# A change to a kernel

A Trainium2 kernel in Tile. Each change is traced through the code before it is run; then its result is given, and at the end why.

## The inputs

From the reference program:

~~~python
kernel_name = 'mk_xattn_ffn_d2_seqx_r4_0a30f8'
~~~

The reference program's inputs, by name, type and shape:

~~~text
x: float32 [16, 112, 256]
ctx_1024: float32 [16, 375, 256]
mask_BxS_bk1: bool [16, 112]
L0_xattn_Wq: float32 [256, 1024]
L0_xattn_Wk: float32 [256, 1024]
L0_xattn_Wv: float32 [256, 1024]
L0_xattn_Wo: float32 [1024, 256]
L0_xattn_bo: float32 [256]
L0_ffn_gate_w: float32 [2, 256]
L0_ffn_w1: float32 [2, 256, 1024]
L0_ffn_b1: float32 [2, 1024]
L0_ffn_w2: float32 [2, 1024, 256]
L0_ffn_b2: float32 [2, 256]
L0_ffn_sw1: float32 [256, 1024]
L0_ffn_sb1: float32 [1024]
L0_ffn_sw2: float32 [1024, 256]
L0_ffn_sb2: float32 [256]
L1_ffn_weight_int8: int8 [256, 256]
L1_ffn_weight_scale: float32 [256, 1]
L1_ffn_bias: float32 [256]
~~~

## The kernel

This version passes the check below. Parts that the changes do not touch are left out, as marked.

~~~python
from collections import deque
from contextlib import ExitStack
import concourse.bass as bass
import concourse.tile as tile
from concourse import bass_isa, mybir
from concourse._compat import with_exitstack
from concourse.masks import make_identity
F32 = mybir.dt.float32
I32 = mybir.dt.int32
BF16 = mybir.dt.bfloat16
I8 = mybir.dt.int8
U8 = mybir.dt.uint8
# ... lines 13 to 15 left out
PSUM = bass.MemoryType.PSUM
P = 128
B, S, D = 16, 112, 256
SK = 375
KC, NKC = 125, 3
# ... lines 21 to 23 left out
DC = D // P
MC = INNER // P
FC = HID // P
GB = 2
NG = B // GB
GT = GB * S
# ... lines 30 to 33 left out
ESCALE = D ** -0.5
ROUND = 1.5 * 2.0**23
UN = 4
UD = INNER // UN
UH = H // UN
QB = S // 4
KB = (SK + 31) // 32
KP = (P, P, SK - 2 * P)
WARM = 4
POOL_PLACES = 7
SORTED = ((0, 8, 128), (8, 12, 112))
NSORT = SORTED[-1][1]
@with_exitstack
def tile_kernel(
    ctx: ExitStack,
# ... lines 49 to 54 stand in the diff
    wv,
    wo,
    bo,
    gate_wt,
    w1,
    b1_t,
    w2,
    b2_t,
    b2_rows,
    sb2_row,
    sw1,
    sb1_t,
    sw2,
    sb2_t,
    wi8_t,
    wscale,
    bias,
    out,
):
    nc = tc.nc
    ctx.enter_context(tc.manual_schedule())
    wpool = ctx.enter_context(tc.tile_pool(name="weights", bufs=1))
    const = ctx.enter_context(tc.tile_pool(name="const", bufs=1))
    ctxp = ctx.enter_context(tc.tile_pool(name="ctx", bufs=3))
    tmp = ctx.enter_context(tc.tile_pool(name="tmp", bufs=2))
    small = ctx.enter_context(tc.tile_pool(name="small", bufs=4))
    first_att = ExitStack()
    awpool = first_att.enter_context(tc.tile_pool(name="att_weights", bufs=1))
    act = first_att.enter_context(tc.tile_pool(name="act", bufs=2))
    dram = ctx.enter_context(tc.tile_pool(name="dram", bufs=1, space=bass.MemoryType.DRAM))
    ps_sc = ctx.enter_context(tc.tile_pool(name="ps_sc", bufs=2, space=PSUM))
    ps_gen = ctx.enter_context(tc.tile_pool(name="ps_gen", bufs=4, space=PSUM))
    def gen(name):
# ... lines 88 to 134 stand in the diff
        act.tile([P, GB * P], F32, tag=f"qT{i}", name=f"qT{i}", bufs=1) for i in range(MC)
    ]
    p_places = [
        act.tile([P, KB * 32], F32, tag=f"p{i}", name=f"p{i}", bufs=1) for i in range(2 * UH - 2)
    ]
    for t in qT_places:
        nc.vector.memset(t, 0.0)
    for t in p_places:
        nc.vector.memset(t[:, SK:], 0.0)
    pi = gen("pi")
    for _ in range(WARM):
        nc.tensor.matmul(pi[:, :SK], idle[:, :P], idle, start=True, stop=True)
    ident = const.tile([P, P], F32, tag="ident", name="ident")
# ... lines 148 to 156 stand in the diff
    negb = const.tile([S, B], F32, tag="negb", name="negb")
    wi_sb = const.tile([P, DC, D], BF16, tag="wi", name="wi")
    def late_constants():
        nc.vector.tensor_tensor(b2sum, b2_sb[:, 0, :], b2_sb[:, 1, :], ALU.add)
        nc.vector.tensor_tensor(b2sum, b2sum, sb2_sb, ALU.add)
        nc.vector.tensor_scalar(negb, mask_sb.bitcast(U8), 1.0, NEG_BIG, ALU.subtract, ALU.mult)
        nc.vector.tensor_copy(wi_sb, wi8_sb.bitcast(I8))
        nc.vector.tensor_tensor(b1_more, b1_sb[:, 1, :], b1_sb[:, 0, :], ALU.subtract)
    b1_more = const.tile([P, FC], F32, tag="b1_more", name="b1_more")
    chains = {}
    places = [0]
    def step(key):
        c = chains[key]
        said = c["steps"].popleft()()
        c["from"] = places[0] + (said if isinstance(said, int) else 0)
        if not c["steps"]:
            del chains[key]
    def pump(count):
        for _ in range(count):
            places[0] += 1
            for key, c in chains.items():
                if c["from"] <= places[0]:
                    step(key)
                    break
    def finish(key):
        while key in chains:
            step(key)
    def chain(key, steps):
        chains[key] = {"steps": deque(steps), "from": 0}
    normed = {}
    def norm(bs, name):
        n = len(bs)
        mv = small.tile([S, n, 2], F32, tag=f"mv{n}", name=f"mv_{name}_{bs[0]}")
        v = small.tile([S, n], F32, tag=f"var{n}", name=f"var_{name}_{bs[0]}")
        y = small.tile([S, n], F32, tag=f"rs_y{n}", name=f"y_{name}_{bs[0]}")
        steps = []
        for i, b in enumerate(bs):
            st = small.tile([S, 6], F32, tag="bn", name=f"bn_{name}_{b}")
            steps.append(lambda st=st, b=b: nc.vector.bn_stats(st, xs[b]))
            steps.append(lambda st=st, i=i: nc.vector.bn_aggr(mv[:, i, :], st))
        def root():
            nc.gpsimd.tensor_scalar(v, mv[:, :, 1], EPS_LN, None, ALU.add)
            nc.gpsimd.tensor_tensor(y, v, half[:, :n], ALU.pow)
            return POOL_PLACES
        steps.append(root)
        def rows(b, i):
# ... lines 203 to 209 stand in the diff
            normed[name, b] = xn
        return steps + [lambda b=b, i=i: rows(b, i) for i, b in enumerate(bs)]
    def transposed(dst, src, name):
        pt = gen(f"pt_{name}")
        for c in range(DC):
            nc.tensor.transpose(
# ... lines 216 to 245 stand in the diff
            nc.tensor.matmul(
                pk[:, :SK],
                wk_sb[:, dc, m * P : (m + 1) * P],
                ctxT[b][:, dc, :],
                start=(dc == 0),
                stop=(dc == DC - 1),
            )
        t = act.tile([P, SK], F32, tag="kT", name=f"kT_{b}_{m}", bufs=2)
        if on_act:
            nc.scalar.copy(t, pk[:, :SK])
        else:
            nc.vector.tensor_copy(t, pk[:, :SK])
        kT[b, m] = t
    def make_v(b, k, cs):
        if cs[0] == 0:
            vv[b, k] = act.tile([P, NKC, UD], F32, tag="v", name=f"v_{b}_{k}", bufs=1)
        pv = gen(f"pv_{b}_{k}_{cs[0]}")
        for n, c in enumerate(cs):
            for dc in range(DC):
                nc.tensor.matmul(
                    pv[: KP[c], n * UD : (n + 1) * UD],
                    ctxT[b][:, dc, c * P : c * P + KP[c]],
                    wv_sb[:, dc, k * UD : (k + 1) * UD],
                    start=(dc == 0),
                    stop=(dc == DC - 1),
                )
        n, kp = len(cs), KP[cs[0]]
        to = vv[b, k][:kp, cs[0] : cs[0] + n, :]
        of = pv[:kp, : n * UD].rearrange("p (c n) -> p c n", c=n)
        if cs[0] == 0:
            nc.scalar.copy(to, of)
        else:
            nc.vector.tensor_copy(to, of)
# ... lines 279 to 290 stand in the diff
            xT0[g] = act.tile([P, DC, GT], F32, tag="xT0", name=f"xT0_{g}", bufs=1)
        transposed(
            xT0[g][:, :, i * S : (i + 1) * S], normed["l0", g * GB + i], f"x0_{g}_{i}"
        )
    def make_q(g, m):
        pq = gen(f"pq_{g}_{m}")
        for dc in range(DC):
            nc.tensor.matmul(
                pq[:, :GT],
                wq_sb[:, dc, m * P : (m + 1) * P],
                xT0[g][:, dc, :],
                start=(dc == 0),
                stop=(dc == DC - 1),
            )
        t = qT_places[(g * MC + m) % len(qT_places)]
        to = t.rearrange("p (a q) -> p a q", q=32)[:, :, :QB]
        of = pq[:, :GT].rearrange("p (a q) -> p a q", q=QB)
# ... lines 308 to 311 left out
        qT[g, m] = t
    probs, pTs, oT = {}, {}, {}
    soft = {}
    def scores(u):
        b, k = divmod(u, UN)
        g, i = divmod(b, GB)
        for j2 in range(2):
            m = 2 * k + j2
            sc = ps_sc.tile([P, 2, 512], F32, tag="sc", name=f"sc_{b}_{m}")
            for j in range(2):
                r = slice(j * DH, (j + 1) * DH)
                nc.tensor.matmul(
                    sc[:, j, :SK],
                    qT[g, m][r, i * P : (i + 1) * P],
                    kT[b, m][r, :],
# ... lines 327 to 329 left out
            nmax = small.tile([P, 2], F32, tag="nmax", name=f"nmax_{b}_{m}")
            nc.vector.tensor_reduce(nmax, sc[:, :, :SK], AX.X, ALU.max, negate=True)
            soft[u, j2] = (sc, nmax)
        probs[u] = []
    def exps(u, j2):
        sc, nmax = soft.pop((u, j2))
        den = small.tile([P, 2], F32, tag="den", name=f"den_{u}_{j2}")
        for j in range(2):
            p = p_places[(u * UH + 2 * j2 + j) % len(p_places)]
            nc.scalar.activation(
                p[:, :SK], sc[:, j, :SK], AF.Exp, bias=nmax[:, j : j + 1], accum_out=den[:, j : j + 1]
            )
            probs[u].append(p)
        soft[u, j2] = den
    def divide(u, j2):
        den = soft.pop((u, j2))
        rden = small.tile([P, 2], F32, tag="rden", name=f"rden_{u}_{j2}")
        nc.vector.reciprocal(rden, den)
        for j in range(2):
            p = probs[u][2 * j2 + j][:, :SK]
            nc.gpsimd.tensor_scalar(p, p, rden[:, j : j + 1], None, ALU.mult)
    def probs_T(p, name, on_act, pool, tag, bufs):
        pt = gen(f"pp_{name}")
        for c in range(NKC):
            nc.tensor.transpose(
                pt[:KC, c * S : (c + 1) * S], p[:, c * KC : (c + 1) * KC], ident[:S, :S]
            )
        t = pool.tile([KC, NKC * S], F32, tag=tag, name=f"pT_{name}", bufs=bufs)
        if on_act:
            nc.scalar.copy(t, pt[:KC, : NKC * S])
        else:
            nc.vector.tensor_copy(t, pt[:KC, : NKC * S])
# ... lines 362 to 370 left out
    def unit_move(u):
        pT = act.tile([P, NKC, 4, UH * 32], F32, tag="pT", name=f"pT_{u}")
        of = blocked.pop(u).rearrange("p (c m) q -> p c m q", m=4)
# ... lines 374 to 381 left out
    def unit_stay(pT, of):
        for i in range(4):
            r = slice(i * 32, (i + 1) * 32)
            nc.scalar.copy(pT[r, :, i, :], of[r, :, i, :])
    def weighted(u):
        b, k = divmod(u, UN)
        if k == 0:
            oT[b] = act.tile([P, MC, S], F32, tag="oT", name=f"oT_{b}", bufs=1)
        pa = gen(f"pa_{b}_{k}")
        pT = pTs.pop(u)
        for j2 in range(2):
            for c in range(NKC):
                for j in range(2):
                    h = 2 * j2 + j
                    nc.tensor.matmul(
# ... lines 397 to 399 left out
                        vv[b, k][: KP[c], c, h * DH : (h + 1) * DH],
                        pT[: KP[c], c, :, h * 32 : h * 32 + QB],
                        start=(c == 0),
                        stop=(c == NKC - 1),
# ... lines 404 to 408 left out
    ffn_in, masked, fin = {}, {}, []
    def attention_out(b):
        po = gen(f"po_{b}")
        for m in range(MC):
            nc.tensor.matmul(
                po[:S, :D], oT[b][:, m, :], big["wo"][:, m, :], start=(m == 0), stop=(m == MC - 1)
            )
        nc.vector.tensor_tensor(xs[b], po[:S, :D], xs[b], ALU.add)
        chain(("l1", b), norm([b], "l1"))
    def ffn_turn(b):
        g, i = divmod(b, GB)
        if i == 0:
            last = g == NG - 1
            pool = fin[0] if last else tmp
            ffn_in[g] = [
                pool.tile([P, DC, GT], F32, tag=f"ffn_x{k}", name=f"ffn_x{k}_{g}", bufs=1)
                for k in range(1 if b < NSORT else 2)
# ... lines 426 to 428 left out
    def gate_scores(b):
        g, i = divmod(b, GB)
        sl = slice(i * S, (i + 1) * S)
        pg = gen(f"pg_{b}")
        for dc in range(DC):
            nc.tensor.matmul(
                pg[:S, :2],
                ffn_in[g][0][:, dc, sl],
# ... lines 437 to 443 left out
    def gate(b):
        gs = gate_scores(b)
        to = small.tile([S, 1], F32, tag="second", name=f"second_{b}")
        nc.vector.tensor_tensor(to, gs[:, 1:2], gs[:, 0:1], ALU.is_gt)
        m1 = tmp.tile([P, D], F32, tag="row", name=f"m1_{b}", bufs=4)[:S]
        nc.gpsimd.tensor_scalar(m1, normed["l1", b], to, None, ALU.mult)
        masked[b] = m1
    def ffn_turn_masked(b):
        g, i = divmod(b, GB)
        transposed(ffn_in[g][1][:, :, i * S : (i + 1) * S], masked[b], f"m1_{b}")
    def sort_gate(b):
        s = sort_of[b]
        gs = gate_scores(b)
        nc.vector.tensor_tensor(second[:, b : b + 1], gs[:, 1:2], gs[:, 0:1], ALU.is_gt)
        if b == s.first:
            nc.vector.tensor_copy(seconds[:, b : b + 1], second[:, b : b + 1])
        else:
            nc.vector.tensor_tensor(
                seconds[:, b : b + 1], seconds[:, b - 1 : b], second[:, b : b + 1], ALU.add
            )
    def sort_place(b):
        s = sort_of[b]
        i = b - s.first
        pr = gen(f"pr_{b}")
        nc.tensor.matmul(
            pr[:S, 0:1], before, second[:, b : b + 1], start=True, stop=(i == 0)
        )
        if i:
            nc.tensor.matmul(
                pr[:S, 0:1], ones[:S, :S], seconds[:, b - 1 : b], start=False, stop=True
            )
        n = small.tile([S, 1], F32, tag="number", name=f"number_{b}")
        nc.vector.scalar_tensor_tensor(
            n, s.mirror[:, i : i + 1], second[:, b : b + 1], s.number[:, i : i + 1], ALU.mult, ALU.add
        )
        nc.vector.tensor_tensor(place[:, b : b + 1], n, pr[:S, 0:1], ALU.subtract)
    def sort_put(b):
        nc.gpsimd.indirect_dma_start(
            sort_of[b].x,
            bass.IndirectOffsetOnAxis(ap=place[:, b : b + 1], axis=0),
# ... lines 484 to 486 left out
    def sort_counts(s):
        pn = gen(f"pn_{s.first}")
        b = s.last - 1
        nc.tensor.matmul(pn[:, 0:1], ones[:S, :], seconds[:, b : b + 1], start=True, stop=True)
        n = small.tile([P, 1], F32, tag="count", name=f"count_{s.first}")
        nc.vector.tensor_copy(n, pn[:, 0:1])
        nc.vector.tensor_scalar(s.which, s.bound, n, None, ALU.is_le)
        nc.vector.tensor_copy(s.index, s.which[0:1, :])
    crow = const.tile([S, 2, D], F32, tag="crow", name="crow")
    def constant_rows():
        rb = small.tile([P, 2, FC], F32, tag="rb", name="rb", bufs=1)
        nc.vector.tensor_scalar(rb, b1_sb, 0.0, None, ALU.max)
        acc = [tmp.tile([P, D], F32, tag="row", name=f"crow{e}", bufs=4) for e in range(2)]
        steps = []
        for f in range(FC):
            for e in range(2):
                w = expert_w[e][1][:, f, :]
                if f == 0:
                    steps.append(
# ... lines 506 to 509 left out
                else:
                    steps.append(
                        lambda e=e, w=w, f=f: nc.vector.scalar_tensor_tensor(
                            acc[e], w, rb[:, e, f : f + 1], acc[e], ALU.mult, ALU.add
                        )
                    )
        steps.append(lambda: nc.vector.tensor_tensor(acc[0], acc[0], acc[1], ALU.subtract))
        steps.append(lambda: nc.vector.tensor_tensor(acc[1][:3], acc[1][:3], b2r_sb, ALU.add))
        constant_rows_acc.append(acc)
        chain("crow", steps)
    constant_rows_acc = []
    def constant_rows_end():
        finish("crow")
        acc = constant_rows_acc.pop()
        pr = gen("pr_c")
        for j, e in enumerate((1, 0)):
            nc.tensor.matmul(
                pr[:S, j * D : (j + 1) * D], ones[:, :S], acc[e], start=True, stop=True
            )
        nc.vector.tensor_copy(crow, pr[:S, : 2 * D].rearrange("p (j d) -> p j d", j=2))
    expert_w = {}
    def load_expert(key, e, part, dma=nc.sync):
        if part == 0:
            t = wpool.tile([P, DC, HID], F32, tag="ew1", name=f"ew1_{key}", bufs=2)
            expert_w[key] = [t, None]
            src = w1
        else:
            t = wpool.tile([P, FC, D], F32, tag="ew2", name=f"ew2_{key}", bufs=2)
# ... lines 538 to 546 stand in the diff
        if part == 0:
            slot_e[s, i] = nc.sync.value_load(s.index[0:1, i : i + 1], min_val=0, max_val=1)
        load_expert((s.first, i), slot_e[s, i], part)
    def slot_rows(s, i):
        t = tmp.tile([P, D], F32, tag="row", name=f"row_{s.first}_{i}", bufs=4)
        nc.sync.dma_start(out=t[: s.slot], in_=s.x[i * s.slot : (i + 1) * s.slot, :])
        slot_of[s, i] = t
    def slot_turn(s, i):
        t = slot_of.pop((s, i))
        n = s.slot
        pt = gen(f"pt_s{s.first}_{i}")
        for c in range(DC):
            nc.tensor.transpose(
                pt[:, c * n : (c + 1) * n], t[:n, c * P : (c + 1) * P], ident[:n, :n]
            )
        xT = tmp.tile([P, DC, P], F32, tag="slot_x", name=f"slot_x{s.first}_{i}", bufs=1)
        nc.scalar.copy(xT[:, :, :n], pt[:, : DC * n].rearrange("p (c s) -> p c s", c=DC))
        b1 = small.tile([P, FC], F32, tag="slot_b1", name=f"slot_b1_{s.first}_{i}", bufs=2)
        nc.vector.scalar_tensor_tensor(
            b1, b1_more, s.which[:, i : i + 1], b1_sb[:, 0, :], ALU.mult, ALU.add
        )
        slot_of[s, i] = (xT, b1)
    class Rows:
        def __init__(self, name, src, parts, wa, ba, wb):
            self.name, self.src, self.parts, self.wa, self.ba, self.wb = name, src, parts, wa, ba, wb
            self.n = src[0].shape[-1] if isinstance(src, list) else src.shape[-1]
            self.acc = ps_sc.tile([P, 2, 512], F32, tag="sc", name=f"acc_{name}")
        def second_layer(self, f, hT):
            n = self.n // self.parts
            for i in range(self.parts):
                nc.tensor.matmul(
                    self.acc[:n, i, :D],
# ... lines 579 to 583 left out
        def run(self):
            behind = deque()
            for f in range(FC):
                ph = gen(f"ph_{self.name}_{f}")
                for dc in range(DC):
                    nc.tensor.matmul(
                        ph[:, : self.n],
                        self.wa[:, dc, f * P : (f + 1) * P],
                        self.src[:, dc, :],
# ... lines 593 to 595 left out
                hT = tmp.tile([P, GT], F32, tag="hT", name=f"hT_{self.name}_{f}", bufs=3)
                to, ba = hT[:, : self.n], self.ba[:, f : f + 1]
                if f % 2:
                    nc.vector.tensor_scalar(to, ph[:, : self.n], ba, 0.0, ALU.add, ALU.max)
                else:
                    nc.scalar.activation(to, ph[:, : self.n], AF.Relu, bias=ba)
                pump(1 + f % 2)
                behind.append((f, hT))
# ... lines 604 to 608 left out
    def shared(g):
        acc = Rows(f"sh{g}", ffn_in[g][0], GB, big["sw1"], sb1_sb, big["sw2"]).run()
        sl = xall[:, g * GB : (g + 1) * GB, :]
        nc.vector.tensor_tensor(sl, acc[:S, :, :D], sl, ALU.add)
        for i in range(GB):
            b = g * GB + i
            nc.gpsimd.tensor_tensor(xs[b], xs[b], crow[:, 0, :], ALU.add)
    def slot_run(s, i):
        xT, b1 = slot_of.pop((s, i))
        wa, wb = expert_w.pop((s.first, i))
        acc = Rows(f"sl{s.first}_{i}", xT[:, :, : s.slot], 1, wa, b1, wb).run()
        y = tmp.tile([P, D], F32, tag="row", name=f"yrow_{s.first}_{i}", bufs=4)
        nc.vector.tensor_copy(y[: s.slot], acc[: s.slot, 0, :D])
        slot_of[s, i] = y
    def slot_store(s, i):
        y = slot_of.pop((s, i))
        nc.sync.dma_start(out=s.y[i * s.slot : (i + 1) * s.slot, :], in_=y[: s.slot])
    got = {}
    def sort_get(b):
        t = tmp.tile([P, D], F32, tag="row", name=f"got_{b}", bufs=4)[:S]
        nc.gpsimd.indirect_dma_start(
            t, None, sort_of[b].y, bass.IndirectOffsetOnAxis(ap=place[:, b : b + 1], axis=0)
        )
        got[b] = t
    def sort_add(b):
        t = got.pop(b)
        steps = [
            lambda: nc.vector.scalar_tensor_tensor(
                t, crow[:, 1, :], second[:, b : b + 1], t, ALU.mult, ALU.add
            ),
            lambda: nc.vector.tensor_tensor(xs[b], xs[b], t, ALU.add),
        ]
        chain(("l2", b), steps + norm([b], "l2"))
    class Experts:
        def __init__(self, g):
            self.g, self.n, self.before = g, 0, None
            self.acc = None
            xT, m1T = ffn_in[g]
            self.steps = []
            for k, (src, wa, ba, wb) in enumerate(
                (
                    (xT, big["sw1"], sb1_sb, big["sw2"]),
                    (m1T, expert_w["last", 1][0], b1_sb[:, 1, :], expert_w["last", 1][1]),
                    (xT, expert_w["last", 0][0], b1_sb[:, 0, :], expert_w["last", 0][1]),
                )
            ):
                self.steps += [(k, f, src, wa, ba, wb) for f in range(FC)]
        def second_layer(self, n, hT):
            _, f, _, _, _, wb = self.steps[n]
            for dc in range(DC):
                nc.tensor.matmul(
# ... lines 660 to 663 left out
                    stop=(n == len(self.steps) - 1),
                )
        def run(self, count):
# ... lines 667 to 669 left out
            for _ in range(count):
                n = self.n
                if n == len(self.steps):
                    return
                k, f, src, wa, ba, wb = self.steps[n]
# ... lines 675 to 677 left out
                ph = gen(f"ph_{g}_{n}")
                for dc in range(DC):
                    nc.tensor.matmul(
                        ph[:, :GT],
                        wa[:, dc, f * P : (f + 1) * P],
                        src[:, dc, :],
# ... lines 684 to 686 left out
                hT = tmp.tile([P, GT], F32, tag="hT", name=f"hT_{g}_{n}", bufs=3)
                if n % 2:
                    nc.vector.tensor_scalar(hT, ph[:, :GT], ba[:, f : f + 1], 0.0, ALU.add, ALU.max)
                else:
                    nc.scalar.activation(hT, ph[:, :GT], AF.Relu, bias=ba[:, f : f + 1])
                pump(1 + n % 2)
                if self.before is not None:
                    self.second_layer(n - 1, self.before)
                self.before = hT
                self.n += 1
        def end(self):
            g = self.g
            self.second_layer(len(self.steps) - 1, self.before)
            yT = []
            for dc in range(DC):
                t = tmp.tile([P, GT], F32, tag="hT", name=f"yT_{g}_{dc}", bufs=3)
                nc.scalar.activation(t, self.acc[:, dc, :GT], AF.Identity, bias=b2sum[:, dc : dc + 1])
                yT.append(t)
            self.yT = yT
        def add(self):
            g, yT = self.g, self.yT
            for i in range(GB):
                b = g * GB + i
                py = gen(f"py_{b}")
                for dc in range(DC):
                    nc.tensor.transpose(
                        py[:S, dc * P : (dc + 1) * P], yT[dc][:, i * S : (i + 1) * S], ident
                    )
                nc.vector.tensor_tensor(xs[b], py[:S, :D], xs[b], ALU.add)
            for i in range(GB):
                chain(("l2", g * GB + i), norm([g * GB + i], "l2"))
    xT2, es, rdens, aT = {}, {}, {}, {}
    def second_1(b):
        xT2[b] = tmp.tile([P, DC, S], F32, tag="xT2", name=f"xT2_{b}", bufs=1)
        finish(("l2", b))
        transposed(xT2[b], normed["l2", b], f"x2_{b}")
    def second_2(b):
        pe = gen(f"pe_{b}")
        for dc in range(DC):
            nc.tensor.matmul(
                pe[:S, :SK], xT2[b][:, dc, :], ctxT2[b][:, dc, :], start=(dc == 0), stop=(dc == DC - 1)
            )
        e = tmp.tile([S, SK], F32, tag="e", name=f"e_{b}", bufs=1)
        nc.vector.tensor_scalar(e, pe[:S, :SK], ESCALE, negb[:, b : b + 1], ALU.mult, ALU.add)
# ... lines 731 to 733 left out
        nc.scalar.activation(e, e, AF.Exp, bias=nmax, accum_out=den)
        rdens[b] = den
        es[b] = e
    def second_3(b):
        aT[b] = probs_T(es[b], f"l2_{b}", b % 2 == 0, tmp, "aT", 1)
    def second_4(b):
        pa = gen(f"pa2_{b}")
        for c in range(NKC):
            nc.tensor.matmul(
                pa[:S, :D],
                aT[b][:, c * S : (c + 1) * S],
                ctx_nat[b][:, c, :],
                start=(c == 0),
                stop=(c == NKC - 1),
# ... lines 748 to 750 left out
        nc.vector.scalar_tensor_tensor(xs[b], pa[:S, :D], rden, xs[b], ALU.mult, ALU.add)
    amax = const.tile([S, B], F32, tag="amax", name="amax")
    x3T = []
    def third_norm(bs):
        chain(("l3", bs[0]), norm(bs, "l3"))
    def third(bs):
        finish(("l3", bs[0]))
        for b in bs:
            if b < NSORT:
                t = tmp.tile([P, DC, S], F32, tag="x3s", name=f"x3s_{b}", bufs=1)
# ... lines 761 to 763 left out
                transposed(x3T[0][:, b, :, :], normed["l3", b], f"x3_{b}")
        for b in bs:
            nc.vector.tensor_reduce(
                amax[:, b : b + 1], normed["l3", b], AX.X, ALU.max, apply_absolute_value=True
            )
            nc.gpsimd.tensor_tensor(xs[b], xs[b], bias_bc, ALU.add)
    q_norm(0, True)
    class Sorted:
        def __init__(self, first, last, slot):
            self.first, self.last, self.slot = first, last, slot
            self.tokens = (last - first) * S
            assert self.tokens % slot == 0
            self.slots = self.tokens // slot + 1
            rows = self.slots * slot
# ... lines 778 to 832 stand in the diff
    def at(u, f, *a):
        extra[u].append((f, a))
    def mid(u, f, *a):
# ... lines 836 to 847 stand in the diff
        at(u0 + UN + 3, ffn_turn, b)
        if b < NSORT:
            mid(u0 + UN + 4, sort_gate, b)
            at(u0 + UN + 4, sort_place, b)
            at(u0 + UN + 5, sort_put, b)
# ... lines 853 to 859 stand in the diff
        for i in range(GB):
            mid(g * GU + 4, q_turn, g + 1, i)
        for k in range(UN):
            for m in (2 * k, 2 * k + 1):
                at((g + 1) * GU - UN + k, make_q, g + 1, m)
# ... lines 865 to 873 stand in the diff
        at(4 + e, load_expert, e, e, 1, nc.scalar)
    at(7, constant_rows)
    mid(9, constant_rows_end)
    experts = {}
    blocks = set()
    for g in range(NSORT // GB):
        u = (g + 1) * GU + UN
        at(u, shared, g)
        blocks.add(u)
    for s in sorts:
        u = s.last * UN + UN
        at(u, sort_counts, s)
        u += 2
        for i in range(s.slots):
            mid(u + i - (i < 2), slot_weights, s, i, 0)
            at(u + i - (i < 2), slot_weights, s, i, 1)
            mid(u + i, slot_rows, s, i)
            mid(u + i + 1, slot_turn, s, i)
            at(u + i + 1, slot_run, s, i)
            blocks.add(u + i + 1)
# ... lines 894 to 903 stand in the diff
            at(u + 1, second_4, b)
            at(u + 1, third_norm, [b])
            mid(u + 3, third, [b])
# ... lines 907 to 919 stand in the diff
        nb, nk = divmod(u + 1, UN)
        vb, vk = divmod(u - 2, UN)
        has_s = u < NU
        has_k = u + 1 < NU
        has_t = 0 <= u - 1 < NU
        has_v = 0 <= u - 2 < NU
        has_w = 0 <= u - 3 < NU
        after_block = u - 1 in blocks
        if has_w and after_block:
            weighted(u - 3)
        if has_t:
            unit_T(u - 1, 0)
            unit_T(u - 1, 1)
        if has_s:
            scores(u)
            exps(u, 0)
            exps(u, 1)
        if has_w and not after_block:
            weighted(u - 3)
        if has_t:
            unit_T(u - 1, 2)
            unit_T(u - 1, 3)
            stay = unit_move(u - 1)
# ... lines 943 to 950 stand in the diff
        if has_v:
            make_v(vb, vk, (0, 1))
        pump(4)
        for f, a in middle[u]:
            f(*a)
        if has_s:
            divide(u, 1)
        if work:
            work()
        pump(4)
        if has_k:
# ... lines 962 to 967 stand in the diff
            pump(2)
    g6, g7 = NG - 2, NG - 1
    for u in range(NU):
        unit(u)
    first = Experts(g6)
    first.run(2)
    for u in range(NU, NU + 3):
        unit(u, lambda: first.run(2))
        first.run(2)
    first_att.close()
    fin.append(ctx.enter_context(tc.tile_pool(name="final", bufs=1)))
# ... lines 979 to 987 stand in the diff
        ffn_turn(b)
        for f, a in rest[: len(rest) // 2]:
            f(*a)
        rest = rest[len(rest) // 2 :]
    first.run(2)
    for f, a in rest:
        f(*a)
    gate(B - 2)
    first.run(1)
    gate(B - 1)
    ffn_turn_masked(B - 2)
# ... lines 999 to 1007 stand in the diff
    )
    first.add()
    last = Experts(g7)
    last.run(3)
    b0, b1 = g6 * GB, g7 * GB
    work = [
        lambda: second_1(b0),
        lambda: (second_2(b0), second_1(b0 + 1)),
        lambda: second_3(b0),
        lambda: (second_4(b0), second_2(b0 + 1)),
        lambda: (second_3(b0 + 1), third_norm([b0])),
        lambda: second_4(b0 + 1),
        lambda: (third([b0]), third_norm([b0 + 1])),
# ... lines 1021 to 1023 left out
    for f in work:
        last.run(2)
        f()
    last.run(len(last.steps))
    last.end()
    last.add()
    for key in list(chains):
        finish(key)
    for f in (second_1, second_2, second_3, second_4):
        for i in range(GB):
            f(b1 + i)
    third_norm([b1, b1 + 1])
    third([b1, b1 + 1])
    amax1 = const.tile([S, 1], F32, tag="amax1", name="amax1")
    nc.vector.tensor_reduce(amax1, amax, AX.X, ALU.max)
    pm = gen("pm")
    nc.tensor.transpose(pm[:1, :S], amax1, ident[:S, :S])
    top = const.tile([1, 1], F32, tag="top", name="top")
    nc.vector.tensor_reduce(top, pm[:1, :S], AX.X, ALU.max)
    pb = gen("pb")
    nc.tensor.matmul(pb[:, :1], ones[0:1, :], top, start=True, stop=True)
    xscale = const.tile([P, 1], F32, tag="xscale", name="xscale")
    nc.vector.tensor_scalar(xscale, pb[:, :1], 1.0 / 127.0, EPS_Q, ALU.mult, ALU.max)
    rscale = const.tile([P, 1], F32, tag="rscale", name="rscale")
    nc.vector.reciprocal(rscale, xscale)
    wsx = fin[0].tile([S, 2, D], F32, tag="wsx", name="wsx")
# ... lines 1050 to 1052 left out
    def quantized(pair):
        t = x3T[0][:, 2 * pair : 2 * pair + 2, :, :]
        nc.vector.tensor_scalar(t, t, rscale, ROUND, ALU.mult, ALU.add)
        xi = fin[0].tile([P, 2, DC, S], BF16, tag="xi", name=f"xi_{pair}", bufs=3)
        nc.scalar.add(xi, t, -ROUND)
        pf = gen(f"pf_{pair}")
        for j in range(2):
            for c in range(DC):
                nc.tensor.matmul(
                    pf[:S, j * D : (j + 1) * D],
# ... lines 1063 to 1068 left out
    def stored(pair):
        y = fin[0].tile([S, 2, D], F32, tag="y", name=f"y_{pair}", bufs=3)
        nc.vector.tensor_tensor(
            y, pfs[pair][:S, : 2 * D].rearrange("p (j d) -> p j d", j=2), wsx, ALU.mult
        )
        nc.gpsimd.tensor_tensor(y, y, xall[:, 2 * pair : 2 * pair + 2, :], ALU.add)
        nc.sync.dma_start(
            out=out[2 * pair : 2 * pair + 2].rearrange("b s d -> s b d"), in_=y
        )
    for pair in range(B // 2 + 1):
        if pair < B // 2:
            quantized(pair)
        if pair > 0:
            stored(pair - 1)
def kernel(**inputs):
    import numpy as np
    import concourse.bacc as bacc
    from concourse.bass_utils import run_bass_kernel_spmd
    def columns(a, lead):
# ... lines 1088 to 1112 stand in the diff
        "bias": a["L1_ffn_bias"],
    }
    nc = bacc.Bacc("TRN2", target_bir_lowering=False, num_devices=1)
    arrays, args = {}, []
    for name, v in laid.items():
        v = np.ascontiguousarray(v)
        if v.dtype.itemsize == 1:
            v = v.view(np.int32)
        arrays[f"in_{name}"] = v
        args.append(
            nc.dram_tensor(f"in_{name}", v.shape, mybir.dt.from_np(v.dtype), kind="ExternalInput").ap()
        )
    out = nc.dram_tensor("out_0", (B, S, D), F32, kind="ExternalOutput").ap()
    with tile.TileContext(nc) as tc:
# ... lines 1127 to 1129 left out
~~~

## The check

Each version is built for the chip and then run in the instruction-level simulator with its race detector on. The run must end, and the outputs must be finite and agree with the reference within bounds. A version can fail by a data race, a semaphore race, a deadlock, NaN or inf, wrong values, a read of memory that it has not written, or a refusal by the build. The simulator fills memory that was never written with NaN and refuses most reads of bytes that still belong to an earlier tile. Tile gives a tile its slot at its first write; tiles of one tag take their slots in the order in which the code first writes them, while other ready work may be reordered; a deadlock over slots is found when the kernel is built. The race detector takes semaphore waits and drains, with what follows from them, as order. Queue order serves between TensorE's matmuls and transposes, except in the row-tile case below; on another engine it does not order a compute instruction's write after an earlier compute instruction's read, whatever the distance. It also counts as data races, when nothing orders them, two engines on one PSUM bank and 32-partition quadrant, reads included; two matmuls from different row tiles of one tiling mode into one bank and quadrant; and two Pool instructions in which different Q7 cores both read or both write the same 16 partitions, the cores being counted from each operand's start partition. A wait on an engine's compute instruction covers its earlier compute instructions. Most reads of SBUF or PSUM bytes last written under another tensor's name are refused, padding included.

## Change 1, to the kernel above

~~~diff
--- before.py
+++ after.py
@@ -49,6 +49,7 @@
     tc: tile.TileContext,
     x,
     ctx_in,
+    ctx_t,
     mask_t,
     wq,
     wk,
@@ -88,47 +89,45 @@
         return ps_gen.tile([P, 512], F32, tag="gen", name=name)
     xall = const.tile([S, B, D], F32, tag="x", name="x")
     xs = [xall[:, b, :] for b in range(B)]
-    ctx_nat = {}
-    def load_ctx(b, again=False):
-        t = ctxp.tile([KC, NKC, D], F32, tag="ctx_nat", name=f"ctx{b}_{int(again)}", bufs=4)
+    ctx_nat, ctxT, ctxT2 = {}, {}, {}
+    def load_ctx(b):
+        pool, bufs = (ctxp, 3) if b < NSORT else (fin[0], B - NSORT)
+        t = pool.tile([KC, NKC, D], F32, tag="ctx_nat", name=f"ctx{b}", bufs=bufs)
         nc.sync.dma_start(out=t, in_=ctx_in[b].rearrange("(c p) d -> p c d", p=KC))
         ctx_nat[b] = t
-    def weight(src, name, dma, parts=1, pool=wpool):
-        rows, cols = src.shape
-        t = pool.tile([P, rows // P, cols], F32, tag=name, name=name)
-        view = src.rearrange("(c p) n -> p c n", p=P)
-        step = cols // parts
-        for i in range(parts):
-            sl = slice(i * step, (i + 1) * step)
-            dma.dma_start(out=t[:, :, sl], in_=view[:, :, sl])
+    def load_ctxT(b, dma=nc.sync):
+        ctxT[b] = ctxp.tile([P, DC, SK], F32, tag="ctxT", name=f"ctxT{b}")
+        dma.dma_start(out=ctxT[b], in_=ctx_t[b])
+    def load_ctxT2(b):
+        pool, bufs = (ctxp, 3) if b < NSORT else (fin[0], B - NSORT)
+        ctxT2[b] = pool.tile([P, DC, SK], F32, tag="ctxT_2", name=f"ctxT2_{b}", bufs=bufs)
+        nc.sync.dma_start(out=ctxT2[b], in_=ctx_t[b])
+    def weight(src, name, dma, pool=wpool):
+        t = pool.tile(list(src.shape), F32, tag=name, name=name)
+        dma.dma_start(out=t, in_=src)
         return t
-    t = ctxp.tile([KC, NKC, D], F32, tag="ctx_nat", name="ctx0_0", bufs=4)
-    view = ctx_in[0].rearrange("(c p) d -> p c d", p=KC)
-    nc.scalar.dma_start(out=t[:S], in_=view[:S])
-    nc.sync.dma_start(out=xall[:, 0:2, :], in_=x[0:2].rearrange("b s d -> s b d"))
-    nc.sync.dma_start(out=t[S:], in_=view[S:])
-    ctx_nat[0] = t
-    ones = const.tile([P, P], F32, tag="ones", name="ones")
-    nc.vector.memset(ones, 1.0)
-    nc.scalar.activation(ones[0:1, 0:1], ones[0:1, 1:2], AF.Identity)
+    nc.sync.dma_start(out=xall[:, 0:2, :], in_=x[:, 0:2, :])
+    load_ctxT(0, nc.scalar)
     first_w = {
         n: awpool.tile([P, DC, INNER], F32, tag=n, name=n) for n in ("wk", "wq", "wv")
     }
     for k in range(UN):
         sl = slice(k * UD, (k + 1) * UD)
         for n, src, dma in (("wk", wk, nc.sync), ("wq", wq, nc.scalar), ("wv", wv, nc.sync)):
-            dma.dma_start(
-                out=first_w[n][:, :, sl], in_=src.rearrange("(c p) n -> p c n", p=P)[:, :, sl]
-            )
-        if k == 1:
-            load_ctx(1)
+            dma.dma_start(out=first_w[n][:, :, sl], in_=src[k])
+        if k == 0:
+            ones = const.tile([P, P], F32, tag="ones", name="ones")
+            nc.vector.memset(ones, 1.0)
+            nc.scalar.activation(ones[0:1, 0:1], ones[0:1, 1:2], AF.Identity)
     wk_sb, wq_sb, wv_sb = (first_w[n] for n in ("wk", "wq", "wv"))
-    nc.sync.dma_start(out=xall[:, 2:4, :], in_=x[2:4].rearrange("b s d -> s b d"))
+    def more_loads():
+        load_ctxT(1)
+        nc.sync.dma_start(out=xall[:, 2:4, :], in_=x[:, 2:4, :])
     def rest_of_x():
-        nc.scalar.dma_start(out=xall[:, 4:, :], in_=x[4:].rearrange("b s d -> s b d"))
+        nc.scalar.dma_start(out=xall[:, 4:, :], in_=x[:, 4:, :])
     big = {}
     def load_big(name, src):
-        big[name] = weight(src, name, nc.scalar, 1, awpool if name == "wo" else wpool)
+        big[name] = weight(src, name, nc.scalar, awpool if name == "wo" else wpool)
     idle = tmp.tile([P, SK], F32, tag="e", name="idle", bufs=1)
     nc.vector.memset(idle, 0.0)
     qT_places = [
@@ -148,9 +147,13 @@
     make_identity(nc, ident)
     half = const.tile([S, GB], F32, tag="half", name="half")
     nc.gpsimd.memset(half, -0.5)
+    late_loads = {}
+    def load_late(*names):
+        for n in names:
+            late_loads.pop(n)()
     def row_to_all(src, name):
         t = const.tile([S, D], F32, tag=name, name=name)
-        nc.gpsimd.dma_start(out=t, in_=src.partition_broadcast(S))
+        late_loads[name] = lambda: nc.gpsimd.dma_start(out=t, in_=src.partition_broadcast(S))
         return t
     bo_bc = row_to_all(bo, "bo")
     b2sum = const.tile([P, DC], F32, tag="b2sum", name="b2sum")
@@ -203,7 +206,7 @@
             if name == "l1":
                 xn = tmp.tile([S, D], F32, tag="xn1", name=f"xn_{name}_{b}")
             else:
-                xn = tmp.tile([S, D], F32, tag="xn", name=f"xn_{name}_{b}", bufs=4)
+                xn = tmp.tile([S, D], F32, tag="xn", name=f"xn_{name}_{b}", bufs=5)
             nc.vector.tensor_scalar(
                 xn, xs[b], mv[:, i, 0:1], y[:, i : i + 1], ALU.subtract, ALU.mult
             )
@@ -216,30 +219,7 @@
                 pt[:, c * S : (c + 1) * S], src[:, c * P : (c + 1) * P], ident[:S, :S]
             )
         nc.scalar.copy(dst, pt[:, : DC * S].rearrange("p (c s) -> p c s", c=DC))
-    ctxT, ctxT2, kT, vv, qT, xT0 = {}, {}, {}, {}, {}, {}
-    def ctxT_part(b, dc):
-        if dc == 0:
-            ctxT[b] = ctxp.tile([P, DC, SK], F32, tag="ctxT", name=f"ctxT{b}")
-        pt = gen(f"pc_{b}_{dc}")
-        for c in range(NKC):
-            nc.tensor.transpose(
-                pt[:, c * KC : (c + 1) * KC],
-                ctx_nat[b][:, c, dc * P : (dc + 1) * P],
-                ident[:KC, :KC],
-            )
-        if b == 0:
-            nc.scalar.copy(ctxT[b][:, dc, :], pt[:, :SK])
-        else:
-            nc.vector.tensor_copy(ctxT[b][:, dc, :], pt[:, :SK])
-    def ctxT_keep(b):
-        nc.sync.dma_start(out=ctxT_d[b], in_=ctxT[b])
-    def ctxT_again(b):
-        if b < NSORT:
-            t = ctxp.tile([P, DC, SK], F32, tag="ctxT_2", name=f"ctxT2_{b}", bufs=2)
-        else:
-            t = fin[0].tile([P, DC, SK], F32, tag="ctxT_2", name=f"ctxT2_{b}", bufs=B - NSORT)
-        nc.sync.dma_start(out=t, in_=ctxT_d[b])
-        ctxT2[b] = t
+    kT, vv, qT, xT0 = {}, {}, {}, {}
     def make_kT(b, m, on_act):
         pk = gen(f"pk_{b}_{m}")
         for dc in range(DC):
@@ -279,12 +259,14 @@
     def q_norm(g, at_once=False):
         bs = list(range(g * GB, (g + 1) * GB))
         steps = norm(bs, "l0")
-        steps.append(
-            lambda: [nc.gpsimd.tensor_tensor(xs[b], xs[b], bo_bc, ALU.add) for b in bs]
-        )
+        if not at_once:
+            steps.append(lambda: add_bo(bs))
         chain(("l0", g), steps)
         if at_once:
             finish(("l0", g))
+    def add_bo(bs):
+        for b in bs:
+            nc.gpsimd.tensor_tensor(xs[b], xs[b], bo_bc, ALU.add)
     def q_turn(g, i):
         finish(("l0", g))
         if i == 0:
@@ -538,9 +520,9 @@
             expert_w.setdefault(key, [None, None])[1] = t
             src = w2
         if isinstance(e, int):
-            src = src[e].rearrange("(c p) n -> p c n", p=P)
+            src = src[e]
         else:
-            src = src[bass.ds(e, 1)].rearrange("e (c p) n -> p (e c) n", p=P)
+            src = src[bass.ds(e, 1)].rearrange("e p c n -> p (e c) n")
         dma.dma_start(out=t, in_=src)
     slot_of, slot_e = {}, {}
     def slot_weights(s, i, part):
@@ -778,55 +760,60 @@
             name = f"s{first}"
             self.x = dram.tile([rows, D], F32, tag=f"x_{name}", name=f"x_{name}")
             self.y = dram.tile([rows, D], F32, tag=f"y_{name}", name=f"y_{name}")
-            nc.gpsimd.dma_start(
+            late_loads[name] = lambda: nc.gpsimd.dma_start(
                 out=self.x.rearrange("(s p) d -> p s d", p=slot),
                 in_=idle[:slot, :D].unsqueeze(1).to_broadcast([slot, self.slots, D]),
             )
             n = last - first
             self.number = const.tile([S, n], F32, tag=f"number_{name}", name=f"number_{name}")
             self.mirror = const.tile([S, n], F32, tag=f"mirror_{name}", name=f"mirror_{name}")
-            nc.gpsimd.iota(
-                self.number, [[S, n]], base=0, channel_multiplier=1,
-                allow_small_or_imprecise_dtypes=True,
-            )
-            nc.gpsimd.iota(
-                self.mirror, [[-S, n]], base=rows - 1, channel_multiplier=-1,
-                allow_small_or_imprecise_dtypes=True,
-            )
             self.bound = const.tile([P, self.slots], F32, tag=f"bound_{name}", name=f"bound_{name}")
-            nc.gpsimd.iota(
-                self.bound, [[-slot, self.slots]], base=self.tokens, channel_multiplier=0,
-                allow_small_or_imprecise_dtypes=True,
-            )
             self.which = const.tile([P, self.slots], F32, tag=f"which_{name}", name=f"which_{name}")
             self.index = const.tile([1, self.slots], I32, tag=f"index_{name}", name=f"index_{name}")
+        def numbers(self):
+            n, rows = self.last - self.first, self.slots * self.slot
+            for t, pattern, base, each in (
+                (self.number, [S, n], 0, 1),
+                (self.mirror, [-S, n], rows - 1, -1),
+                (self.bound, [-self.slot, self.slots], self.tokens, 0),
+            ):
+                nc.gpsimd.iota(
+                    t, [pattern], base=base, channel_multiplier=each,
+                    allow_small_or_imprecise_dtypes=True,
+                )
     sorts = [Sorted(*a) for a in SORTED]
     sort_of = {b: s for s in sorts for b in range(s.first, s.last)}
     before = const.tile([S, S], F32, tag="before", name="before")
-    nc.gpsimd.affine_select(
-        before, ones[:S, :S], [[1, S]], ALU.is_gt, 0.0, base=0, channel_multiplier=-1
-    )
+    def sort_numbers():
+        nc.gpsimd.affine_select(
+            before, ones[:S, :S], [[1, S]], ALU.is_gt, 0.0, base=0, channel_multiplier=-1
+        )
+        for s in sorts:
+            s.numbers()
     second = const.tile([S, NSORT], F32, tag="second", name="second")
     seconds = const.tile([S, NSORT], F32, tag="seconds", name="seconds")
     place = const.tile([S, NSORT], I32, tag="place", name="place")
-    ctxT_d = dram.tile([B, P, DC, SK], F32, tag="ctxT_d", name="ctxT_d")
     x3T_d = dram.tile([NSORT, P, DC, S], F32, tag="x3T_d", name="x3T_d")
     def small_const(src, name, dtype=F32):
         t = const.tile(list(src.shape), dtype, tag=name, name=name)
-        nc.gpsimd.dma_start(out=t, in_=src)
+        late_loads[name] = lambda: nc.gpsimd.dma_start(out=t, in_=src)
         return t
     gw_sb = small_const(gate_wt, "gate")
     b1_sb = small_const(b1_t, "b1")
     sb1_sb = small_const(sb1_t, "sb1")
     b2_sb = small_const(b2_t, "b2")
     sb2_sb = small_const(sb2_t, "sb2")
-    b2r_sb = const.tile([3, D], F32, tag="b2_rows", name="b2_rows")
-    nc.gpsimd.dma_start(out=b2r_sb[:2], in_=b2_rows)
-    nc.gpsimd.dma_start(out=b2r_sb[2:], in_=sb2_row)
+    b2r_sb = tmp.tile([3, D], F32, tag="slot_x", name="b2_rows", bufs=1)
+    late_loads["b2_rows"] = lambda: (
+        nc.gpsimd.dma_start(out=b2r_sb[:2], in_=b2_rows),
+        nc.gpsimd.dma_start(out=b2r_sb[2:], in_=sb2_row),
+    )
     mask_sb = small_const(mask_t, "mask", I32)
     bias_bc = row_to_all(bias, "bias")
     wi8_sb = tmp.tile([P, DC, D // 4], I32, tag="row", name="wi8", bufs=4)
-    nc.gpsimd.dma_start(out=wi8_sb, in_=wi8_t.rearrange("(c p) n -> p c n", p=P))
+    late_loads["wi"] = lambda: nc.gpsimd.dma_start(
+        out=wi8_sb, in_=wi8_t.rearrange("(c p) n -> p c n", p=P)
+    )
     NU = B * UN
     extra = [[] for _ in range(NU + 8)]
     middle = [[] for _ in range(NU + 8)]
@@ -836,12 +823,8 @@
         middle[u].append((f, a))
     for b in range(B):
         u0 = b * UN
-        if b + 1 < B:
-            at(u0, ctxT_part, b + 1, 0)
-            at(u0 + 1, ctxT_part, b + 1, 1)
-            at(u0 + 2, ctxT_keep, b + 1)
         if b + 2 < B:
-            at(u0 + 2, load_ctx, b + 2)
+            at(u0 + 2, load_ctxT, b + 2)
         at(u0 + UN + 2, attention_out, b)
         if b >= B - GB:
             continue
@@ -853,7 +836,6 @@
             continue
         mid(u0 + UN + 4, gate, b)
         at(u0 + UN + 4, ffn_turn_masked, b)
-    at(0, ctxT_keep, 0)
     GU = GB * UN
     for g in range(NG - 1):
         at(g * GU + 2, q_norm, g + 1)
@@ -865,9 +847,19 @@
     for k in range(1, UN):
         for m in (2 * k, 2 * k + 1):
             mid(k - 1, make_q, 0, m)
-    at(1, late_constants)
+    at(0, more_loads)
     at(0, load_big, "wo", wo)
     at(1, rest_of_x)
+    at(1, load_late, "bo")
+    at(3, load_late, "gate", "b1", "sb1")
+    at(3, add_bo, range(GB))
+    at(4, load_late, *(f"s{s.first}" for s in sorts))
+    at(5, sort_numbers)
+    at(5, load_late, "b2", "sb2")
+    at(6, load_late, "b2_rows")
+    at(9, load_late, "mask", "bias")
+    at(10, load_late, "wi")
+    at(12, late_constants)
     at(2, load_big, "sw1", sw1)
     at(3, load_big, "sw2", sw2)
     for e in range(2):
@@ -894,10 +886,10 @@
             mid(u + i + 2, slot_store, s, i)
         u += s.slots + 3
         for b in range(s.first, s.last):
-            mid(u - 2, sort_get, b)
-            at(u, load_ctx, b, True)
+            at(u - 2, sort_get, b)
+            at(u - 2, load_ctxT2, b)
+            at(u - 1, load_ctx, b)
             mid(u - 1, sort_add, b)
-            mid(u - 1, ctxT_again, b)
             mid(u, second_1, b)
             at(u, second_2, b)
             mid(u + 1, second_3, b)
@@ -907,13 +899,11 @@
             u += 1
     for j, e in enumerate((1, 0)):
         for part in range(2):
-            mid(NU - 3 + j, load_expert, ("last", e), e, part)
-    for dc in range(DC):
-        ctxT_part(0, dc)
+            mid(NU - 5 + 2 * j + part, load_expert, ("last", e), e, part)
     make_kT(0, 0, True)
-    make_kT(0, 1, True)
     for i in range(GB):
         q_turn(0, i)
+    make_kT(0, 1, True)
     for m in range(2):
         make_q(0, m)
     def unit(u, work=None):
@@ -943,8 +933,6 @@
         pump(3)
         if has_k:
             make_kT(nb, 2 * nk, True)
-        if has_t:
-            unit_stay(*stay)
         if has_s:
             divide(u, 0)
         pump(3)
@@ -962,6 +950,8 @@
             make_kT(nb, 2 * nk + 1, True)
         if has_v:
             make_v(vb, vk, (2,))
+        if has_t:
+            unit_stay(*stay)
         pump(4)
         for f, a in extra[u]:
             f(*a)
@@ -979,9 +969,9 @@
     x3T.append(fin[0].tile([P, B, DC, S], F32, tag="x3T", name="x3T"))
     ws_bc = fin[0].tile([S, D], F32, tag="wscale", name="wscale")
     nc.gpsimd.dma_start(out=ws_bc, in_=wscale.partition_broadcast(S))
-    for i in range(GB):
-        load_ctx(g6 * GB + i, True)
-        ctxT_again(g6 * GB + i)
+    for b in range(NSORT, NSORT + 2):
+        load_ctxT2(b)
+        load_ctx(b)
     rest = [(f, a) for u in range(NU + 3, NU + 8) for f, a in middle[u] + extra[u]]
     for b in range(B - GB, B):
         first.run(3)
@@ -999,9 +989,9 @@
     first.run(1)
     ffn_turn_masked(B - 1)
     first.end()
-    for i in range(GB):
-        load_ctx(g7 * GB + i, True)
-        ctxT_again(g7 * GB + i)
+    for b in range(NSORT + 2, B):
+        load_ctxT2(b)
+        load_ctx(b)
     nc.sync.dma_start(
         out=x3T[0][:, :NSORT, :, :].rearrange("p b c s -> p b (c s)"),
         in_=x3T_d.rearrange("b p c s -> p b (c s)"),
@@ -1088,25 +1078,30 @@
         a = a.reshape(*lead, -1, P)
         return np.moveaxis(a, -1, 0)
     a = {k: np.asarray(v) for k, v in inputs.items()}
+    def on_partitions(a, parts=1):
+        a = a.reshape(*a.shape[:-2], -1, P, parts, a.shape[-1] // parts)
+        a = np.moveaxis(a, (-2, -3, -4), (-4, -3, -2))
+        return a.squeeze(-4) if parts == 1 else a
     laid = {
-        "x": a["x"],
+        "x": a["x"].transpose(1, 0, 2),
         "ctx": a["ctx_1024"],
+        "ctx_t": on_partitions(a["ctx_1024"].transpose(0, 2, 1)),
         "mask_t": a["mask_BxS_bk1"].T,
-        "wq": a["L0_xattn_Wq"],
-        "wk": a["L0_xattn_Wk"],
-        "wv": a["L0_xattn_Wv"],
-        "wo": a["L0_xattn_Wo"],
+        "wq": on_partitions(a["L0_xattn_Wq"], UN),
+        "wk": on_partitions(a["L0_xattn_Wk"], UN),
+        "wv": on_partitions(a["L0_xattn_Wv"], UN),
+        "wo": on_partitions(a["L0_xattn_Wo"]),
         "bo": a["L0_xattn_bo"],
         "gate_wt": columns(a["L0_ffn_gate_w"], (2,)).transpose(0, 2, 1),
-        "w1": a["L0_ffn_w1"],
+        "w1": on_partitions(a["L0_ffn_w1"]),
         "b1_t": columns(a["L0_ffn_b1"], (2,)),
-        "w2": a["L0_ffn_w2"],
+        "w2": on_partitions(a["L0_ffn_w2"]),
         "b2_t": columns(a["L0_ffn_b2"], (2,)),
         "b2_rows": a["L0_ffn_b2"],
         "sb2_row": a["L0_ffn_sb2"].reshape(1, -1),
-        "sw1": a["L0_ffn_sw1"],
+        "sw1": on_partitions(a["L0_ffn_sw1"]),
         "sb1_t": columns(a["L0_ffn_sb1"], ()),
-        "sw2": a["L0_ffn_sw2"],
+        "sw2": on_partitions(a["L0_ffn_sw2"]),
         "sb2_t": columns(a["L0_ffn_sb2"], ()),
         "wi8_t": a["L1_ffn_weight_int8"].T,
         "wscale": a["L1_ffn_weight_scale"].reshape(-1),
~~~

### Trace

**Step 1. Inventory, in diff order.**
- The signature gains `ctx_t`.
- `load_ctx` uses `ctxp` with 3 bufs for b<12, else `fin[0]` with 4. `load_ctxT` (tag `ctxT`, 3 bufs) and `load_ctxT2` (tag `ctxT_2`, 3 or 4 bufs) are new. `weight`, `first_w` and the x loads read pre-laid inputs.
- `late_loads` defers the DMAs of bo, bias, the small constants, the sort fills and wi8.
- `xn` goes from 4 to 5 bufs. The PE ctx transposes and the DRAM tile `ctxT_d` are gone.
- `add_bo` is split out; group 0 is done at unit 3.
- `load_expert` uses the new w1/w2 layouts.
- iota and affine_select are deferred; `b2r_sb` moves to tag `slot_x`.
- The schedule of loads, `sort_get`, last-expert loads, `unit_stay`, and `make_kT(0,1)` moves.
- The host layout gains `on_partitions`.

**Step 2. Layouts.** With parts=4, wq (256,1024) reshapes to (2,128,4,256). The moveaxis sends parts to -4, P to -3 and c to -2, giving (4,128,2,256). `src[k]` is [128,2,256] and fits `first_w[n][:, :, sl]` with UD=256. For ctx_t, (16,256,375) becomes (16,128,2,375), matching [P, DC, SK]. x is (112,16,256), matching `xall`. wo gives (128,8,256) and `big["wo"][:, m, :]` is [128,256]. The order x, ctx, ctx_t, mask_t equals the signature order.

**Step 3. Dynamic expert slice.** `src[bass.ds(e, 1)].rearrange("e p c n -> p (e c) n")` merges e (count 1, stride P·C·N) with c (stride N). Could the build refuse the merge, since e's stride is not C times c's? With count 1 the merged dimension is exactly c, addressed with stride N from a dynamic offset, so the view exists. Whether the rearrange code special-cases count 1 is not printed. This stays a small residual.

**Step 4. ctxT rotation.** Reads of `ctxT[b]`: `make_kT` in units 4b-1..4b+2, `make_v` in units 4b+2..4b+5. `load_ctxT(b+3)` sits in `extra[4b+6]`. For b=0 the last read is unit 5 and ctxT3 is written at the end of unit 6, so three slots suffice. ctxT1 is loaded in extra[0] and read in unit 3. For b=12, the last read is unit 53 and ctxT15 loads in extra[54]. No cycle.

**Step 5. Second-layer loads.** Sort 0: u=36, then 38, 8 slots, then 49; b=0..7 take u=49..56. Sort 8: 52, 54, 5 slots, then 62..65. ctxT_2 of b is written in extra[u-2] and read by `second_2` in extra[u]; b+2's load is in extra[u] too, but was appended later, so at most three are live. ctx_nat of b is written in extra[u-1] and read by `second_4` in extra[u+1]; b+2's load comes behind it there. Again three. `fin[0]` is touched only for b≥12, after `fin.append`, with four slots for four batches.

**Step 6. `sort_get` moved, tag `row` (4 bufs).** `mid(47, slot_store, s, 7)` runs before extra[47], so the gather follows every store to `s.y`. Could `row` lock up? The busiest point is middle[56]: row_8_1, yrow_8_0 and m1_12, and, in the worst case that no pump has yet written its reads, got_7 (written in extra[54]) make four. Next `second_1(7)` finishes the chain, so got_7 is free by then at the latest, `slot_store` frees yrow, `slot_turn` frees row_8_1, and then `slot_rows` 2 writes. Four suffice, and got tiles live shorter than before. wi8 is first written in extra[10], after the crow accumulators were last read in middle[9], and read at 12.

**Step 7. Deferred constants.** Each popped name exists: bo, gate, b1, sb1, s0, s8, b2, sb2, b2_rows, mask, bias, wi.
- bo is loaded in extra[1], and its first add is behind `q_norm(1)` of extra[2].
- gate is loaded at 3, read by `sort_gate` in middle[8].
- b1 is loaded at 3, read by `constant_rows` at 7; sb1 is read by `shared(0)` at 12.
- The s0/s8 fills run at 4, before the first scatter at extra[9]. They read `idle`, whose tag `e` is next written at extra[49].
- `sort_numbers` is at 5, with `before` first read in extra[8].
- b2 and sb2 (5), mask (9) and wi (10) precede `late_constants` (12). negb is read first in extra[49], b1_more in middle[39].
- bias_bc is loaded at 9, read first in middle[52].

Each lambda captures variables local to its own call.

**Step 8. `b2r_sb` in `slot_x`.** It is written in extra[6] and read by the last crow step, finished by middle[9] at the latest. `slot_x0_0` is first written in middle[39]. One slot serves both, and slot reads cover only the written `: s.slot` columns.

**Step 9. bo for group 0.** `add_bo(range(GB))` in extra[3] must precede `attention_out(0)` in extra[6], where xs gains `po`, and must follow the norm reads of xs[0], xs[1], finished by `q_norm(0, True)`. Both hold, with the Pool write against earlier DVE reads left to the tracked dependencies of `xall`.

**Step 10. Last experts.** The loads are in middle[59], [60], [61], [62]. At 59, ew1 is held by sort 8 slot 4 (read in extra[59]); slot 3 was read in extra[58], so the second slot is free. ew2 is written at 60 after slot 4's run. Part 1 follows part 0 of each key. No wait points at later code.

**Step 11. `unit_stay`.** It now follows `make_v` (2,) in the same unit. pT of u-1 is consumed by `weighted` in unit u+2, and pT of u+1 is first written there after that. `of` comes from the popped block, and the next `unit_T` is in the next unit. The four partition blocks start at 0, 32, 64, 96 on ScalarE. Lines of `unit_move` are left out; the copy is still before the only printed reader. The pairing of `kT` slots with `make_kT(0,1)` after `q_turn` is unaffected: two slots, two tiles.

**Step 12. Space.** While attention lives: ctx_nat -3072 B, ctxT_2 +3000, xn +1024, b2_rows -1024: net -72 B before padding. The final pool: x3T 14336, ctxT_2 12000, ctx_nat 12288, ffn_x 3584, y 6144, xi 2688, wsx 2048, wscale 1024, about 54 KB. The freed attention pools include 32768 B of weights and over 40 KB of act tiles, so it fits.

**Step 13. DMA ordering.** The Trainium skill's DMA page says that only a completion semaphore orders dependent DMAs. Fill, scatter, store and gather all go through tracked DRAM tiles, and dropping `ctxT_d` removes one such dependency with both its ends. New ctx_t reads touch a read-only input.

**Step 14. Weighing.** No step reached a fault. The riskiest new access is the dynamic w1/w2 view of step 3, followed by the reuse of `slot_x`, which the end of the crow chain, by middle[9] at the latest, closes. The forecast is that the version passes.

Verdict before the run: it passes the check (chance of passing: 87 in 100).

### Result

The version passed the check. It also gave the right result on a Trainium2 chip.

## Why change 1 passed

A near version deadlocked:

~~~text
DeadlockException: Deadlock detected!
Tile xn_l3_1_6386 (needed by I-6387, InstTensorScalarPtr from kernel.py::210) is waiting for a slot of tag 'xn' of pool 'tmp' (bufs=4); all of that tag's slots are held by xn_l0_14_6235, xn_l0_15_6239, xn_l2_3_6359, xn_l3_0_6292.
Tile pt_x0_7_0_6460 (needed by I-6461, InstMatmult from kernel.py::218) is waiting for a slot of tag 'gen' of pool 'ps_gen' (bufs=4); all of that tag's slots are held by pa_12_1_6407, pg_11_6452, pk_13_2_6436, pv_12_2_0_6446.
If the tiles on a line above must be live at the same time, raise bufs= for their tag or give some of them another tag.
  line 1121, in kernel: with tile.TileContext(nc) as tc:
~~~

From that version to this one:

~~~diff
--- before.py
+++ after.py
@@ -207,5 +207,5 @@
                 xn = tmp.tile([S, D], F32, tag="xn1", name=f"xn_{name}_{b}")
             else:
-                xn = tmp.tile([S, D], F32, tag="xn", name=f"xn_{name}_{b}", bufs=4)
+                xn = tmp.tile([S, D], F32, tag="xn", name=f"xn_{name}_{b}", bufs=5)
             nc.vector.tensor_scalar(
                 xn, xs[b], mv[:, i, 0:1], y[:, i : i + 1], ALU.subtract, ALU.mult
@@ -804,5 +804,5 @@
     b2_sb = small_const(b2_t, "b2")
     sb2_sb = small_const(sb2_t, "sb2")
-    b2r_sb = const.tile([3, D], F32, tag="b2_rows", name="b2_rows")
+    b2r_sb = tmp.tile([3, D], F32, tag="slot_x", name="b2_rows", bufs=1)
     late_loads["b2_rows"] = lambda: (
         nc.gpsimd.dma_start(out=b2r_sb[:2], in_=b2_rows),
~~~

The tightest place is tag `xn` around unit 52. `at(g * GU + 2, q_norm, g + 1)` starts `l0_14` and `l0_15` at unit 50, and their reader `q_turn` runs in `middle[52]`. The second-layer chains overlap this, and the change leaves the units in which all these chains start as they were; only the work and the pumps between them differ. `l3_0` starts in `extra[50]` and is read by `third` in `middle[52]`; `l2_3` starts in `middle[51]` and is read by `second_1` in `middle[52]`; `l3_1` starts in `extra[51]`. Pumps can write all five before `middle[52]`, and `bufs=5` holds them. Later `xn` writes come after the `q_turn` calls have freed two slots.

With `bufs=4`, the message lists exactly the other four as holders while `xn_l3_1` waits. Its second line is likely the other half of the cycle. `pt_x0_7_0`, the `q_turn` transpose that would help free `l0_14`, waits for a `gen` slot. Holder `pg_11` is read by the VectorE copy in `gate_scores`, called by `sort_gate(11)`, which the code writes after the blocked `xn_l3_1`. The rule comes from the message, the stated check and the kernel's `tc.manual_schedule()`: a tile needs a free slot at its first write, tiles of one tag are first written in code order, and each engine issues its instructions in the order written.

The trace in hindsight. The forecast was right. The deciding place was not examined, however: step 12 treats `xn` only as "+1024" bytes, and no step counts its live tiles. The count is five (`l0_14`, `l0_15`, `l2_3`, `l3_0`, `l3_1`) against five slots. Step 6 made this kind of count for `row`, and recounting gives its four as a worst case; steps 4 and 5 also recount correctly. Step 12's net of -72 B and final pool of 54112 B hold as raw sums, before padding. The pass settles step 3's doubt about merging `e` and `c`: the build accepts the view and the values are right. Step 11 rested partly on left-out lines of `unit_move`.

To carry over. When a rescheduling change raises a tag's `bufs`, list every tile of that tag live at the busiest unit, including tiles from other phases that pumped chains may write early, and check that the readers freeing them do not come behind the blocked write.
